# A change to a kernel

A Trainium2 kernel in raw Bass. Each change is traced through the code before it is run; then its result is given, and at the end why.

## The inputs

From the reference program:

~~~python
kernel_name = 'mk_gnn_preln_d2_gnn_r8_d3d61d'
~~~

The reference program's inputs, by name, type and shape:

~~~text
x: float32 [1250, 1024]
src: int32 [20000]
dst: int32 [20000]
edge_weight: float32 [20000]
L0_gnn_wenc: float32 [500, 1024]
L0_gnn_benc: float32 [500]
L0_gnn_wdec: float32 [1024, 500]
L0_gnn_bdec: float32 [1024]
L0_gnn_conv_weight: float32 [500, 500]
L0_gnn_lin_weight: float32 [500, 500]
L1_gnn_W: float32 [1024, 1024]
L1_gnn_b: float32 [1024]
~~~

## The kernel

This version passes the check below. Parts that the changes do not touch are left out, as marked.

~~~python
from contextlib import ExitStack
import concourse.bass as bass
from concourse import mybir
ALU = mybir.AluOpType
ACT = mybir.ActivationFunctionType
AX = mybir.AxisListType.X
F32 = mybir.dt.float32
F32R = mybir.dt.float32r
F16 = mybir.dt.float16
BF16 = mybir.dt.bfloat16
I32 = mybir.dt.int32
U32 = mybir.dt.uint32
NODES, D, F, EDGES = 1250, 1024, 500, 20000
P = 128
T = 10
KD = D // P
KF = 4
FP = KF * P
B = 2 * P
NB = 5
S = 500
NS = 3
W = 25
NW = NODES // W
WS = S // W
WC = W * T
SUB = 5
SD = W // SUB
KC = SD * T
ROWS = NODES // SD
EP = 125
RG = ROWS // EP
ALIGN = 16
ROW = 128
HC = EDGES // ALIGN // EP
CH = EDGES // EP
RING = 3
UNITS = 4
STG = 4
XBANKS = 6
LATE = 2
XRING = 6
WPARTS = 3
LAG = 3
SIGS = 4
FIRST = 6
ZRING = 9
AHEAD = 2
HSCALE = 1024.0
MAGIC = 12582912.0
EPS = 1e-5
KEY, SLO, W1, W2, W3 = range(5)
QS = ((0, 4), (4, 8), (8, 10))
W1_LOADS = 4
W1_CUTS = {(0, 0): (0, 1, 2, 3, 4), (0, 1): (5,), (0, 2): (6,), (0, 3): (7,)}
def tile_rows(t):
    return min(P, NODES - P * t)
def feat_rows(f):
    return min(P, F - P * f)
def block_cols(b):
    return min(B, NODES - B * b)
def agg_cols(n):
    return min(S, NODES - S * n)
def schedule():
    def turn(b):
        return [("t", b, q) for q in range(KD // 2)]
    def statistics(a, b):
        return [("stats", t) for t in range(a, b)] + [("scale", a, b)]
    def norms(b):
        return [("norm", 2 * b), ("norm", 2 * b + 1)]
    def encoder(b):
        return [("e", b, f) for f in range(KF)]
    def mix(*lists):
        return [s for _, _, s in sorted(((j + 0.5) / len(l), i, s) for i, l in enumerate(lists) for j, s in enumerate(l))]
    cut_we = [("cut", "we", k) for k in range(KD)]
    cut_wc = [("cut", "wc", k) for k in range(KF)]
    cut_wl = [("cut", "wl", k) for k in range(KF)]
    steps = [("stats", 0), ("starts",), ("stats", 1), ("scale", 0, 2)] + norms(0) + turn(0) + [("lo", *s) for s in turn(0)] + cut_we
    dense = encoder(0)[:2] + statistics(2, 4) + norms(1) + encoder(0)[2:] + turn(1) + [("edges",)]
    for b in range(1, NB - 1):
        dense += mix(statistics(2 * b + 2, 2 * b + 4) + norms(b + 1), encoder(b)[:2]) + turn(b + 1)
        if b == NB - 2:
            dense += [("load", "wc")]
        dense += encoder(b)[2:]
    dense += mix(encoder(NB - 1), cut_wc) + [("load", "wl")]
    dense += [("g", t) for t in range(5)] + mix(cut_wl, [("g", t) for t in range(5, T)]) + [("swl", 0, f) for f in range(KF)]
    cost = {"e": 1.1, "g": 2.0, "swl": 1.5}
    stream = [(0, ("hot", 0)), (0, ("hot", 1))]
    for w in range(NW):
        stream += [(w, ("win", w))]
        if w == WS + STG:
            stream += [(w, ("raw", 0))]
        if w + 2 < NW:
            stream += [(w, ("hot", w + 2))]
    begin = dense.index(("edges",)) + 1
    total, spent, late = sum(cost.get(s[0], 0.0) for s in dense[begin:]), 0.0, []
    for i, s in enumerate(dense + [("end",)]):
        while stream and i >= begin and (stream[0][0] * total <= spent * NW or s[0] == "end"):
            if stream[0][1] == ("hot", 0):
                steps += [("lo", *g) for g in late]
                late = []
            steps += [stream.pop(0)[1]]
            if len(late) > LAG:
                steps += [("lo", *late.pop(0))]
        if s[0] != "end":
            steps += [s]
            if i >= begin:
                spent += cost.get(s[0], 0.0)
        if s[0] in ("e", "g", "t", "edges"):
            late += [s]
        if len(late) > LAG:
            steps += [("lo", *late.pop(0))]
    steps += [("lo", *g) for g in late]
    turned = [("c", t, q) for t in range(T) for q in range(len(QS))]
    steps += [("general",)]
    for n in range(NS):
        if n:
            steps += [("swl", n, f) for f in range(KF)]
        units = [("unit", n, k) for k in range(T)]
        steps += units[:AHEAD]
        for k in range(T):
            steps += units[k + AHEAD:k + AHEAD + 1]
            if turned and (n == 0 and k > 1 or n == 1):
                steps += [turned.pop(0) for _ in range(2) if turned]
                if not turned:
                    steps += [("load", "wd")]
# ... lines 127 to 151 left out
def build(nc, x, edge_rows, heads_dst, nat_src, nat_dst, nat_w,
          wenc, benc, wdec, wconv, wlin, w1, b1, out):
    adj = nc.dram_tensor("adj_scratch", (P, NW, WC), F32).ap()
    rest = nc.dram_tensor("rest_scratch", (P, T, NODES), F16).ap()
    STEPS = schedule()
    banks_of, before_in_bank, accs, his, last, turns = {}, {}, {}, {}, {}, {}
    def bank_for(g, first, n):
        i = turns.get((first, n), 0)
        turns[first, n] = i + 1
        banks_of[g] = first + i % n
        before_in_bank[g] = last.get(banks_of[g])
        last[banks_of[g]] = g
    dense = (0, XBANKS)
# ... lines 165 to 171 left out
        elif s[0] in ("t", "e", "g", "z", "bias", "edges"):
            bank_for(s, *dense)
        elif s[0] in ("p", "o"):
# ... lines 175 to 183 left out
    with ExitStack() as ctx:
        base = (nc.sbuf_base + 31) // 32 * 32
        def at(name, shape, dt, off):
            n = 1
            for s in shape[1:]:
                n *= s
            assert base + off + n * (2 if dt in (F16, BF16) else 4) <= nc.sbuf_usable_end, name
            return nc.alloc_sbuf_tensor_at(name, shape, dt, offset=base + off)
        def sem(name):
            return ctx.enter_context(nc.semaphore(name))
        top = [0]
        def small(name, shape, dt):
            n = 1
            for s in shape[1:]:
                n *= s
            off = top[0]
            top[0] += (n * (2 if dt in (F16, BF16) else 4) + 31) // 32 * 32
            return at(name, shape, dt, off)
# ... lines 202 to 209 left out
        ident16 = small("ident16", [128, 128], F16)
        identb = small("identb", [128, 128], BF16)
        lane = small("lane", [128, 128], F32)
        pcol = small("pcol", [128, 1], F32)
# ... lines 214 to 216 left out
        stats = small("stats", [P, 2, 2, 6], F32)
        mv = small("mv", [P, T, 2], F32)
# ... lines 219 to 223 left out
        dis = small("dis", [P, T], F32)
# ... lines 225 to 227 left out
        csum = small("csum", [P, T], F32)
        cb = small("cb", [P, T], F32)
        minus_half = small("minus_half", [P, 2], F32)
        epsc = small("epsc", [P, 1], F32)
        wbase = small("wbase", [EP, RG], F32)
# ... lines 233 to 237 left out
        R_HT = (top[0] + 31) // 32 * 32
        R_C = R_HT + 40000
        R_H0T = R_HT + 65536 + 4 * B * ZRING
        R_STG = R_H0T + 32768
        R_RAW = R_STG + 4000 + SIGS * B * 4
        R_G = R_RAW + 20000
        R_OX = R_G + 40960
        R_X = R_OX + (RING * SUB * (256 + 8 * KC) + 31) // 32 * 32
        R_END = R_X + 4 * 4096
# ... lines 247 to 249 left out
        h0T = [[at(f"h0T{b}{i}", [P, KD, B], F32R, R_H0T + 16384 * b + 8192 * i) for i in range(2)] for b in range(2)]
# ... lines 251 to 254 left out
        we = [at(f"we{i}", [P, KD, F], F32R, R_G + 16000 * i) for i in range(2)]
        h0 = [at(f"h0_{i}", [P, D], F32, R_X + 4096 * i if i < 4 else R_G + 32768 + 4096 * (i - 4)) for i in range(XRING)]
        edges = at("edges", [EP, RG, 3, ROW], I32, R_RAW)
        er = [at(f"er{i}", [EP, RG, ROW], F32, R_RAW + 3072 + 1024 * i) for i in range(5)]
        fld = at("fld", [EP, 5, RG, ROW], BF16, R_RAW + 3072 + 1024 * 5)
# ... lines 260 to 262 left out
        before = at("before", [EP, HC, ROWS], F16, R_C)
        wc = [at(f"wc{i}", [P, KF, F], F32R, R_X + 8000 * i) for i in range(2)]
        g_ = [at(f"g{i}", [P, T, F], F32R, R_G + 20000 * i) for i in range(2)]
        wl = [at(f"wl{i}", [P, KF, F], F32R, R_H0T + 8000 * i) for i in range(2)]
        units = [at(f"unit{i}", [P, UNITS, S], F32R, R_H0T + 16384 + 8000 * i) for i in range(2)]
# ... lines 268 to 273 left out
        raw = at("raw", [P, WS, T, W], F32, R_RAW)
# ... lines 275 to 286 left out
        cut_of = {
            "we": (at("we_raw", [P, KD, F], F32, R_G + 16000), we),
            "wc": (at("wc_raw", [P, KF, F], F32, R_X + 8000), wc),
            "wl": (at("wl_raw", [P, KF, F], F32, R_H0T + 8000), wl),
            "wd": (at("wd_raw", [P, KF, D], F32, R_C), wd),
            "w1": (at("w1_raw", [P, KD, D], F32, R_HT + 32768), w1s),
        }
        bank = [ctx.enter_context(nc.psum_tensor(f"bank{i}", [128, 512], F32)) for i in range(8)]
# ... lines 295 to 297 left out
        rows_in = sem("rows_in")
# ... lines 299 to 302 left out
        we_in = [sem(f"we_in{i}") for i in range(2)]
# ... lines 304 to 309 left out
        iotas = sem("iotas")
        idents = sem("idents")
        vec = sem("vec")
# ... lines 313 to 326 left out
        acc_ready = sem("acc_ready")
# ... lines 328 to 330 left out
        cut_ready = {n: sem(f"{n}_ready") for n in ("we", "wc", "wl", "wd", "w1")}
        sig_ready = sem("sig_ready")
        mv_ready = sem("mv_ready")
        std_ready = sem("std_ready")
        var_ready = sem("var_ready")
        power_ready = sem("power_ready")
        deg_parts = sem("deg_parts")
        deg_sums = sem("deg_sums")
        dsq_ready = sem("dsq_ready")
        rstd_ready = sem("rstd_ready")
        relu_ready = sem("relu_ready")
        wl_used = sem("wl_used")
        unit_hi = sem("unit_hi")
# ... lines 344 to 361 left out
        def acc_done(eng, g):
            eng.wait_ge(acc_ready, accs[g] + 1)
        def hi_done(eng, g):
            eng.wait_ge(hi_ready, his[g] + 1)
        def read_done(eng, g):
            eng.wait_ge(bank_free, accs[g] + 1)
        def cut_done(eng, name, k):
            eng.wait_ge(cut_ready[name], k + 1)
        def cut_lo(eng, ops, s):
            raw_w, parts = cut_of[s[1]]
            eng.wait_ge(cut_hi, cuts[s] + 1)
            ops.tensor_tensor(parts[1][:, s[2], :], raw_w[:, s[2], :], parts[0][:, s[2], :].bitcast(F32),
                              ALU.subtract).then_inc(cut_ready[s[1]], 1)
        def loaded(eng, name, k):
            done = {"w1": w1_in[k * W1_LOADS // KD], "we": we_in[k * 2 // KD]}.get(name) or cut_in[name]
            eng.wait_ge(done, 16)
        def z_free(eng, b, k):
            i = b * KD + k - ZRING
            if i >= 0:
                acc_done(eng, ("o", 2 * (i // KD) + 1, 1))
        @block.sync
        def _(sp):
            def rows(a, t):
                return a[P * t:P * t + tile_rows(t), :]
            def load_raw(n, done):
                sp.dma_start(raw[:, 0:agg_cols(n) // W, :, :].rearrange("p w s d -> p w (s d)"),
                             adj[:, WS * n:WS * n + agg_cols(n) // W, :]).then_inc(done, 16)
            sp.dma_start(heads_i[:], heads_dst).then_inc(heads_in, 16)
            for t in range(XRING):
                sp.dma_start(h0[t][0:tile_rows(t), :], rows(x, t)).then_inc(x_in[t], 16)
                if t in (1, 3):
                    ks = slice(KD // 4 * (t - 1), KD // 4 * (t + 1))
                    sp.dma_start(cut_of["we"][0][:, ks, :], wenc.rearrange("(k p) f -> p k f", p=P)[:, ks, :]).then_inc(we_in[t // 2], 16)
            sp.dma_start(benc_c[:], benc).then_inc(benc_in, 16)
            for s in STEPS:
                if s[0] == "win":
                    w = s[1]
                    sp.wait_ge(stage_ready, w + 1)
                    sp.dma_start(adj[:, w, :], stage[:, w % STG, :]).then_inc(stage_out[w % STG], 16)
# ... lines 401 to 414 left out
                elif s[0] == "t" and s[2] == KD // 2 - 1:
                    acc_done(sp, s)
                    for t in range(2 * s[1] + XRING, min(2 * s[1] + XRING + 2, T)):
                        sp.dma_start(h0[t % XRING][0:tile_rows(t), :], rows(x, t)).then_inc(x_in[t], 16)
                elif s == ("load", "wc"):
                    acc_done(sp, ("t", NB - 1, KD // 2 - 1))
                    sp.dma_start(cut_of["wc"][0][:], wconv.rearrange("(k p) f -> p k f", p=P)).then_inc(cut_in["wc"], 16)
                elif s == ("load", "wl"):
                    acc_done(sp, ("e", NB - 1, KF - 1))
                    sp.dma_start(cut_of["wl"][0][:], wlin.rearrange("(k p) f -> p k f", p=P)).then_inc(cut_in["wl"], 16)
                elif s == ("load", "w1"):
                    acc_done(sp, ("p", T - 1, 1))
                    for i in range(W1_LOADS):
                        ks = slice(KD * i // W1_LOADS, KD * (i + 1) // W1_LOADS)
                        sp.dma_start(cut_of["w1"][0][:, ks, :],
                                     w1.rearrange("(k p) f -> p k f", p=P)[:, ks, :]).then_inc(w1_in[i], 16)
                elif s[0] == "raw":
                    n = s[1]
# ... lines 433 to 451 left out
                elif s[0] == "layer1":
                    read_done(sp, ("p", T - 1, 1))
                    m = sp.value_load(missed[0:1, 0:1], min_val=0, max_val=1)
                    with sp.If(m != 0):
                        for b in range(NB):
                            if b:
                                sp.wait_ge(rest_used, b)
                            sp.dma_start(a2_rest[:, :, 0:block_cols(b)], rest[:, :, B * b:B * b + block_cols(b)]).then_inc(rest_in, 16)
                            sp.wait_ge(rest_in, 16 * (b + 1))
                        acc_done(sp, ("bias",))
                        for b in range(NB):
                            if b:
                                acc_done(sp, ("z", b - 1, KD - 1))
                            sp.dma_start(a2_rest[:, :, 0:block_cols(b)], rest[:, :, B * b:B * b + block_cols(b)]).then_inc(rest_in, 16)
                            sp.wait_ge(rest_in, 16 * (NB + b + 1))
                    sp.wait_ge(stage_ready, NW)
                elif s[0] == "o":
# ... lines 469 to 479 left out
        def _(pool):
            def iota(o, pattern, first, step):
                nc.gpsimd.iota(o, pattern, base=first, channel_multiplier=step,
                               allow_small_or_imprecise_dtypes=True).then_inc(iotas, 1)
            iota(lane[:], [[1, 128]], 0, 0)
            iota(pcol[:], [[0, 1]], 0, 1)
            iota(firsts[:], [[SD, ROWS]], 0, 0)
            iota(wbase[:], [[-SD * EP, RG]], 0, -SD)
            iota(iota_s[:], [[1, 128]], 0, 0)
            iota(iota_k[:], [[1, WC]], 1, 0)
            nc.gpsimd.memset(epsc[:], EPS).then_inc(iotas, 1)
            nc.gpsimd.memset(ones[:], 1.0).then_inc(iotas, 1)
            nc.gpsimd.memset(ones16[:], 1.0).then_inc(iotas, 1)
            nc.gpsimd.memset(mv[:], 1.0).then_inc(iotas, 1)
            nc.gpsimd.memset(minus_half[:], -0.5).then_inc(iotas, 1)
            pool.wait_ge(iotas, 11)
            nc.gpsimd.memset(hT[0][96:128, KF - 1, :].bitcast(F32), 1.0).then_inc(bias_rows, 1)
            nc.gpsimd.memset(hT[1][96:128, KF - 1, :].bitcast(F32), 0.0).then_inc(bias_rows, 1)
            pool.wait_ge(bias_rows, 2)
            pool.wait_ge(starts_ready, 1)
            for j in range(RG):
                nc.gpsimd.indirect_dma_start(edges[:, j, :, :].rearrange("p f e -> p (f e)"), None, edge_rows,
                                             bass.IndirectOffsetOnAxis(ap=start[:, j:j + 1], axis=0)).then_inc(rows_in, 16)
            pool.wait_ge(iotas, 11)
            for s in STEPS:
                if s[0] == "scale":
                    t0, t1 = s[1:]
                    pool.wait_ge(var_ready, t0 // 2 + 1)
                    nc.gpsimd.tensor_tensor(std[:, t0:t1], dis[:, t0:t1], minus_half[:, 0:t1 - t0], ALU.pow).then_inc(power_ready, 1)
                elif s[0] == "general":
                    pool.wait_ge(missed_ready, 1)
                    m = pool.value_load(missed[0:1, 0:1], min_val=0, max_val=1)
                    with pool.If(m != 0):
                        pool.wait_ge(stage_ready, NW)
                        nc.gpsimd.memset(dacc[:], 0.0).then_inc(gen_deg, 1)
                        with pool.Fori(0, NW) as w:
                            pool.wait_ge(gen_deg, w + 1)
                            pool.wait_ge(gen_stage, 3 * w + 3)
                            nc.gpsimd.tensor_tensor(dacc[:], dacc[:], stage[:, 1, :], ALU.add).then_inc(gen_deg, 1)
                        pool.wait_ge(gen_deg, NW + 1)
                    pool.wait_ge(stage_ready, NW)
                elif s[0] == "o":
                    t = s[1]
                    n = tile_rows(t)
                    pool.wait_ge(bt_ready, t + 1)
                    pool.wait_ge(h1_ready, T)
                    nc.gpsimd.tensor_tensor(x1[t][0:n, :], x1[t][0:n, :], bt[0:n, :], ALU.add).then_inc(xo_ready, 1)
        @block.scalar
        def _(act):
            act.wait_ge(iotas, 11)
            for s in STEPS:
                if s[0] == "norm":
                    t = s[1]
                    n = tile_rows(t)
                    act.wait_ge(rstd_ready, t // 2 + 1)
                    nc.scalar.activation(h0[t % XRING][0:n, :], h0[t % XRING][0:n, :], ACT.Relu, bias=nbias[0:n, t:t + 1],
                                         scale=rstd[0:n, t:t + 1]).then_inc(relu_ready, 1)
                elif s[0] == "roots1":
                    t = s[1]
                    n = tile_rows(t)
                    act.wait_ge(mv_ready, T + t + 1)
                    nc.scalar.activation(std[0:n, t:t + 1], mv[0:n, t:t + 1, 1], ACT.Sqrt, bias=epsc[0:n, :]).then_inc(std_ready, 1)
                elif s[0] == "degrees":
                    act.wait_ge(deg_sums, 1)
                    nc.scalar.activation(dsq[:], deg[:], ACT.Sqrt).then_inc(dsq_ready, 1)
                elif s[0] == "cut":
                    raw_w, parts = cut_of[s[1]]
                    loaded(act, s[1], s[2])
                    if s[1:] == ("w1", 0):
                        act.wait_ge(h1_ready, T)
                    nc.scalar.copy(parts[0][:, s[2], :], raw_w[:, s[2], :]).then_inc(cut_hi, 1)
                elif s[0] == "t":
                    b, q = s[1:]
# ... lines 553 to 556 left out
                    nc.scalar.copy(h0T[b % 2][0][:, 2 * q:2 * q + 2, 0:n],
                                   bank[banks_of[s]][:, 0:2 * B].rearrange("p (k n) -> p k n", k=2)[:, :, 0:n]).then_inc(hi_ready, 1)
                elif s[0] == "e":
                    b, f = s[1:]
# ... lines 561 to 569 left out
                    nc.scalar.activation(sig[0:m, i, 0:n], bank[banks_of[s]][0:m, 0:n], ACT.Sigmoid,
                                         bias=benc_c[0:m, f:f + 1]).then_inc(sig_ready, 1)
                elif s[0] == "g":
                    t = s[1]
                    n = tile_rows(t)
                    acc_done(act, s)
                    nc.scalar.copy(g_[0][0:n, t, :], bank[banks_of[s]][0:n, 0:F]).then_inc(hi_ready, 1)
                elif s[0] == "edges":
                    act.wait_ge(cap_acc, 1)
                    for o, i, c in ((kkey[:], 0, 0), (skey[:], 0, ROWS), (wq[:, :, 0, :], 1, 0), (wq[:, :, 1, :], 1, ROWS)):
                        ins = nc.scalar.copy(o, wbank[i][:, c:c + ROWS].unsqueeze(2).broadcast_to([128, ROWS, 2]))
                    ins.then_inc(cols_ready, 1)
                elif s[0] == "win":
                    w = s[1]
                    act.wait_ge(pair_used, w + 1)
                    o = wbank[w % 2][:, 0:2 * WC].rearrange("p (i c s d) -> p c i s d", i=SUB, c=2, s=T)
                    nc.scalar.copy(cnt[:, :, W * w:W * w + W].rearrange("p s (i d) -> p i s d", i=SUB), o[:, 0]).then_inc(cnt_ready, 1)
                    if w >= STG:
                        act.wait_ge(stage_out[w % STG], 16 * (w // STG))
                    nc.scalar.copy(stage[:, w % STG, :].rearrange("p (s i d) -> p i s d", s=T, i=SUB), o[:, 1]).then_inc(stage_ready, 1)
                elif s[0] == "general":
                    act.wait_ge(missed_ready, 1)
                    m = act.value_load(missed[0:1, 0:1], min_val=0, max_val=1)
                    with act.If(m != 0):
# ... lines 594 to 596 left out
                        with act.Fori(0, NW) as w:
                            act.wait_ge(gen_used, CH * w + CH + 1)
                            act.wait_ge(gen_deg, w + 1)
                            nc.scalar.copy(stage[:, 0, :], wbank[0][:, WC:2 * WC]).then_inc(gen_stage, 1)
                            nc.scalar.copy(cnt[:, :, bass.ds(w * W, W)],
                                           wbank[0][:, 0:WC].rearrange("p (s d) -> p s d", d=W)).then_inc(gen_stage, 1)
                            nc.scalar.copy(stage[:, 1, :], wbank[0][:, 0:WC]).then_inc(gen_stage, 1)
                            act.wait_ge(gen_stage, 3 * w + 3)
                            act.dma_start(adj[:, bass.ds(w, 1), :], stage[:, 0:1, :]).then_inc(gen_out, 16)
                            act.wait_ge(gen_out, 16 * w + 16)
                        with act.Fori(0, NW) as w:
                            act.wait_ge(gen_rest, 2 * w + 2)
                            act.dma_start(rest[:, :, bass.ds(w * W, W)], rest16[1][:].rearrange("p (t d) -> p t d", d=W)).then_inc(gen_out, 16)
                            act.wait_ge(gen_out, 16 * NW + 16 * w + 16)
                        act.wait_ge(gen_rest, 2 * NW)
# ... lines 612 to 641 left out
                elif s[0] == "z":
                    b, k = s[1:]
                    acc_done(act, s)
                    z_free(act, b, k)
                    nc.scalar.copy(z[0][:, (b * KD + k) % ZRING, 0:block_cols(b)], bank[banks_of[s]][:, 0:block_cols(b)]).then_inc(hi_ready, 1)
                elif s[0] == "o":
                    t = s[1]
# ... lines 649 to 651 left out
                    if t >= 1:
                        act.wait_ge(xo_ready, t)
                    nc.scalar.activation(bt[0:n, :], b1_bc[0:n, :], ACT.Copy, scale=cb[0:n, t:t + 1]).then_inc(bt_ready, 1)
        @block.vector
        def _(dve):
            chain = [0]
            v = nc.vector
            def link(ins):
                chain[0] += 1
                ins.then_inc(vec, 1)
                dve.wait_ge(vec, chain[0])
            def divide(o, tmp, a, n):
                link(v.tensor_scalar(tmp, a, 1.0 / n, -(n - 1) / (2.0 * n), ALU.mult, ALU.add))
                link(v.tensor_scalar(o, tmp, MAGIC, MAGIC, ALU.add, ALU.subtract))
            def statistics(t, src, n, rows):
                for i in range(2):
                    if n > 1 and i == 0:
                        dve.wait_ge(mv_ready, n - 1)
                    ins = v.bn_stats(stats[0:rows, t % 2, i, :], src[:, 512 * i:512 * (i + 1)])
                link(ins)
                v.bn_aggr(mv[0:rows, t, :], stats[0:rows, t % 2, :, :].rearrange("p a b -> p (a b)")).then_inc(mv_ready, 1)
            def norm1(t):
                n = tile_rows(t)
                dve.wait_ge(mv_ready, T + t + 1)
                dve.wait_ge(std_ready, t + 1)
                r, m = rstd[0:n, t:t + 1], nbias[0:n, t:t + 1]
                link(v.reciprocal(r, std[0:n, t:t + 1]))
                link(v.tensor_tensor(r, r, dis_s[0:n, t:t + 1], ALU.mult))
                v.scalar_tensor_tensor(m, mv[0:n, t, 0:1], -1.0, r, ALU.mult, ALU.mult).then_inc(rstd_ready, 1)
            dve.wait_ge(iotas, 11)
            v.tensor_scalar(ident16[:], lane[:], pcol[:], None, ALU.is_equal)
            v.tensor_scalar(identb[:], lane[:], pcol[:], None, ALU.is_equal)
            v.tensor_scalar(ident[:], lane[:], pcol[:], None, ALU.is_equal).then_inc(idents, 1)
            dve.wait_ge(idents, 1)
            dve.wait_ge(heads_in, 16)
            link(v.tensor_copy(heads[:], heads_i[:]))
            for c in range(HC):
                ins = v.tensor_scalar(before[:, c, :], firsts[:], heads[:, c:c + 1], None, ALU.is_gt)
            ins.then_inc(before_ready, 1)
            for s in STEPS:
# ... lines 692 to 694 left out
                    dve.wait_ge(x_in[t], 16)
                    statistics(t, h0[t % XRING][0:n, :], t, n)
                elif s[0] == "starts":
                    dve.wait_ge(starts_acc, 1)
                    link(v.tensor_scalar(start_f[:], wbank[1][0:EP, 2 * ROWS + 2:2 * ROWS + 2 + RG], -1.0, 0.0, ALU.add, ALU.max))
                    v.tensor_copy(start[:], start_f[:]).then_inc(starts_ready, 1)
                elif s[0] == "scale":
                    t0, t1 = s[1:]
                    dve.wait_ge(mv_ready, t1)
                    y, q, var = std[:, t0:t1], dsq[:, t0:t1], dis[:, t0:t1]
                    v.tensor_scalar(var, mv[:, t0:t1, 1], EPS, None, ALU.add).then_inc(var_ready, 1)
                    dve.wait_ge(power_ready, t0 // 2 + 1)
                    link(v.scalar_tensor_tensor(q, y, -0.5, y, ALU.mult, ALU.mult))
                    link(v.tensor_tensor(q, q, var, ALU.mult))
                    link(v.scalar_tensor_tensor(rstd[:, t0:t1], q, 1.5, y, ALU.add, ALU.mult))
                    v.scalar_tensor_tensor(nbias[:, t0:t1], mv[:, t0:t1, 0], -1.0, rstd[:, t0:t1], ALU.mult, ALU.mult).then_inc(rstd_ready, 1)
                elif s[0] == "cut":
                    cut_lo(dve, v, s)
                elif s[0] == "edges":
                    dve.wait_ge(rows_in, 16 * RG)
                    wt = edges[:, :, 2, :].bitcast(F32)
                    sf, df, a, b, r = [e[:] for e in er]
                    f = [fld[:, i, :, :] for i in range(5)]
                    v.tensor_copy(sf, edges[:, :, 0, :])
                    link(v.tensor_copy(f[W1], wt))
                    v.tensor_copy(df, edges[:, :, 1, :])
                    link(v.tensor_tensor(r, wt, f[W1], ALU.subtract))
                    link(v.tensor_scalar(a, sf, 1.0 / P, -(P - 1) / (2.0 * P), ALU.mult, ALU.add))
                    v.tensor_copy(f[W2], r)
                    link(v.tensor_scalar(b, a, MAGIC, MAGIC, ALU.add, ALU.subtract))
                    v.tensor_tensor(f[W3], r, f[W2], ALU.subtract)
                    v.scalar_tensor_tensor(f[SLO], b, -float(P), sf, ALU.mult, ALU.add)
                    link(v.tensor_tensor(df, df, wbase[:].unsqueeze(2).broadcast_to([EP, RG, ROW]), ALU.add))
                    link(v.tensor_scalar(a, df, 0.0, None, ALU.is_ge))
                    link(v.scalar_tensor_tensor(sf, df, float(SD), a, ALU.is_lt, ALU.mult))
                    v.tensor_reduce(cap[:], sf.rearrange("p g e -> p (g e)"), AX, ALU.add)
                    link(v.scalar_tensor_tensor(a, b, float(SD), df, ALU.mult, ALU.add))
                    v.scalar_tensor_tensor(f[KEY], a, 1.0, sf, ALU.add, ALU.mult).then_inc(fields_ready, 1)
                elif s == ("lo", "edges"):
                    s = s[1:]
                    acc_done(dve, s)
                    v.tensor_copy(wq[:, :, 2, :], bank[banks_of[s]][:, 0:ROWS].unsqueeze(2).broadcast_to([128, ROWS, 2])).then_inc(bank_free, 1)
                    dve.wait_ge(cols_ready, 1)
                    v.tensor_scalar(missed[:], wbank[0][0:1, 2 * ROWS:2 * ROWS + 1], float(EDGES), None, ALU.is_lt).then_inc(missed_ready, 1)
                elif s[0] == "hot":
                    w = s[1]
# ... lines 741 to 747 left out
                    v.tensor_tensor(key, places, kkey[:, ws, :].unsqueeze(2).broadcast_to([128, SUB, KC // 2, 2]),
                                    ALU.is_equal).then_inc(key_ready, 1)
                    v.tensor_tensor(o_src[:, r, :, :].rearrange("p w (c i) -> p w c i", i=2), lanes,
                                    skey[:, ws, :].unsqueeze(2).broadcast_to([128, SUB, 64, 2]), ALU.is_equal)
                    dve.wait_ge(key_ready, w + 1)
                    shape = [128, SUB, WPARTS, KC // 2, 2]
                    v.tensor_tensor(o_key[:, r, :, 1:, :].rearrange("p w n (c i) -> p w n c i", i=2), key.unsqueeze(2).broadcast_to(shape),
                                    wq[:, ws, :, :].unsqueeze(3).broadcast_to(shape), ALU.mult).then_inc(pair_ready, 1)
                elif s[:2] == ("lo", "t"):
                    s = s[1:]
# ... lines 758 to 783 left out
                        def glink(ins):
                            n[0] += 1
                            ins.then_inc(gen_fields, 1)
                            dve.wait_ge(gen_fields, n[0])
# ... lines 788 to 801 left out
                        def keyed(m_, rel, hi_, width):
                            v.tensor_scalar(a, rel, 0.0, None, ALU.is_ge).then_inc(gen_fields, 1)
                            dve.wait_ge(gen_fields, m_ + 1)
                            v.scalar_tensor_tensor(a, rel, float(width), a, ALU.is_lt, ALU.mult).then_inc(gen_fields, 1)
                            dve.wait_ge(gen_fields, m_ + 2)
                            v.scalar_tensor_tensor(d_, hi_, float(width), rel, ALU.mult, ALU.add).then_inc(gen_fields, 1)
                            dve.wait_ge(gen_fields, m_ + 3)
                            v.scalar_tensor_tensor(key, d_, 1.0, a, ALU.add, ALU.mult).then_inc(gen_fields, 1)
# ... lines 810 to 938 left out
        def _(pe):
            def take(g):
                if before_in_bank[g] is not None:
                    read_done(pe, before_in_bank[g])
                elif banks_of[g] >= XBANKS:
                    pe.wait_ge(stage_ready, NW)
                return bank[banks_of[g]]
            def product(o, lhs, rhs, first, last):
                pe.matmul(o, lhs[0], rhs[0], start=first, stop=False, skip_group_check=True)
                pe.matmul(o, lhs[0], rhs[1], start=False, stop=False, skip_group_check=True)
                return pe.matmul(o, lhs[1], rhs[0], start=False, stop=last, skip_group_check=True)
# ... lines 950 to 965 left out
            def layer1(parts):
                for s in STEPS[STEPS.index(("layer1",)) + 1:]:
                    if s[0] == "bias":
# ... lines 969 to 976 left out
                        if len(parts) > 1:
                            for b in range(NB):
# ... lines 979 to 985 left out
                                if b < NB - 1:
                                    ins.then_inc(rest_used, 1)
                        ins.then_inc(acc_ready, 1)
                    elif s[0] == "z":
                        b, f = s[1:]
# ... lines 991 to 998 left out
                        else:
                            ins = layer1_z(take(s)[:, 0:c], b, f, range(T), parts)
                        ins.then_inc(acc_ready, 1)
                    elif s[0] == "o":
                        t = s[1]
# ... lines 1004 to 1007 left out
                        for i, k in [(i, k) for k in range(KD) for i in range(2)] if t == 0 else [(i, k) for i in range(2) for k in range(KD)]:
                            cut_done(pe, "w1", k)
                            slot = (t // 2 * KD + k) % ZRING
                            ins = product(os[i], [z[j][:, slot, c:c + n] for j in range(2)],
                                          [w1s[j][:, k, 512 * i:512 * (i + 1)] for j in range(2)], k == 0, k == KD - 1)
                            if k == KD - 1:
                                ins.then_inc(acc_ready, 1)
            pe.wait_ge(before_ready, 1)
            for j in range(RG):
                for c in range(HC):
                    ins = pe.matmul(wbank[1][0:EP, 2 * ROWS + 2 + j:2 * ROWS + 3 + j], before[:, c, EP * j:EP * (j + 1)], ones16[0:EP, :],
                                    start=(j == 0 and c == 0), stop=(c == HC - 1), skip_group_check=True)
            ins.then_inc(starts_acc, 1)
            for s in STEPS:
                if s[0] == "edges":
                    pe.wait_ge(fields_ready, 1)
                    for i, (o, c) in enumerate(((wbank[0], 0), (wbank[0], ROWS), (wbank[1], 0), (wbank[1], ROWS), (take(s), 0))):
# ... lines 1025 to 1027 left out
                        if i == 3:
                            ins.then_inc(fields_turned, 1)
                    ins.then_inc(acc_ready, 1)
                    pe.matmul(wbank[0][0:1, 2 * ROWS:2 * ROWS + 1], cap[:], ones[0:EP, 0:1], start=False, stop=True,
                              skip_group_check=True).then_inc(cap_acc, 1)
# ... lines 1033 to 1043 left out
                        ins = pe.matmul(o[:, KC:2 * KC], o_src[:, r, i, :], o_key[:, r, i, 3, :], start=False, stop=(i == SUB - 1),
                                        skip_group_check=True)
                    ins.then_inc(pair_used, 1)
                elif s[0] == "t":
                    b, q = s[1:]
                    o = take(s)
                    pe.wait_ge(relu_ready, 2 * b + 2)
                    for i in range(2):
                        for j in range(2):
                            k, t = 2 * q + i, 2 * b + j
                            n = tile_rows(t)
                            ins = pe.transpose(o[:, B * i + P * j:B * i + P * j + n], h0[t % XRING][0:n, 128 * k:128 * (k + 1)],
                                               ident[0:n, 0:n])
                    ins.then_inc(acc_ready, 1)
                elif s[0] == "e":
                    b, f = s[1:]
                    m, c = feat_rows(f), block_cols(b)
                    o = take(s)[0:m, 0:c]
                    read_done(pe, ("t", b, KD // 2 - 1))
                    for k in range(KD):
                        cut_done(pe, "we", k)
                        ins = product(o, [we[i][:, k, P * f:P * f + m] for i in range(2)],
                                      [h0T[b % 2][i][:, k, 0:c] for i in range(2)], k == 0, k == KD - 1)
                    ins.then_inc(acc_ready, 1)
                elif s[0] == "g":
                    t = s[1]
                    n = tile_rows(t)
                    o = take(s)[0:n, 0:F]
                    read_done(pe, ("e", t // 2, KF - 1))
                    for k in range(KF):
                        cut_done(pe, "wc", k)
                        r = feat_rows(k)
                        ins = product(o, [hT[i][0:r, k, P * t:P * t + n] for i in range(2)],
                                      [wc[i][0:r, k, :] for i in range(2)], k == 0, k == KF - 1)
                    ins.then_inc(acc_ready, 1)
                elif s[0] == "general":
                    pe.wait_ge(missed_ready, 1)
                    m = pe.value_load(missed[0:1, 0:1], min_val=0, max_val=1)
                    with pe.If(m != 0):
                        def pair(k, first):
                            pe.wait_ge(gen_pair, k + 1)
                            key, o = gen_key[:], wbank[0]
                            pe.matmul(o[:, 0:WC], gen_src[0][:], key, start=first, stop=False, skip_group_check=True)
                            for part in gen_src[1:]:
                                ins = pe.matmul(o[:, WC:2 * WC], part[:], key, start=False, stop=False, skip_group_check=True)
                            ins.then_inc(gen_used, 1)
                        def counted(k, first):
                            pe.wait_ge(gen_pair, k + NW * CH + 1)
                            pe.matmul(wbank[0][:, 0:WC], gen_src[0][:], gen_key[:], start=first, stop=False,
                                      skip_group_check=True).then_inc(gen_used, 1)
# ... lines 1094 to 1164 left out
def kernel(**inputs):
# ... lines 1166 to 1169 left out
    def rows(v, pad):
        v = np.concatenate([v, np.full(ROW + ALIGN, pad, v.dtype)]).view(np.int32)
        return np.lib.stride_tricks.sliding_window_view(v, ROW)[0:EDGES + ALIGN:ALIGN]
    def natural(v):
        return np.ascontiguousarray(v.reshape(EP, CH))
    def padded(v):
        return np.ascontiguousarray(np.concatenate([v, np.zeros((FP - len(v), *v.shape[1:]), v.dtype)]))
# ... lines 1177 to 1188 left out
    args = [nc.dram_tensor(n, v.shape, mybir.dt.from_np(v.dtype), kind="ExternalInput").ap() for n, v in arrays.items()]
    out = nc.dram_tensor("out", (NODES, D), F32, kind="ExternalOutput").ap()
# ... lines 1191 to 1194 left out
~~~

## The check

Each version is built for the chip and then run in the instruction-level simulator with its race detector on. The run must end, and the outputs must be finite and agree with the reference within bounds. A version can fail by a data race, a semaphore race, a deadlock, NaN or inf, wrong values, a read of memory that it has not written, or a refusal by the build. The simulator fills memory that was never written with NaN and refuses most reads of bytes that still belong to an earlier tile.

## Change 1, to the kernel above

~~~diff
--- before.py
+++ after.py
@@ -41,11 +41,13 @@
 LATE = 2
 XRING = 6
 WPARTS = 3
-LAG = 3
+LAG = 2
 SIGS = 4
 FIRST = 6
 ZRING = 9
 AHEAD = 2
+OPEN = 4.0
+PAIR = 2
 HSCALE = 1024.0
 MAGIC = 12582912.0
 EPS = 1e-5
@@ -64,8 +66,8 @@
 def schedule():
     def turn(b):
         return [("t", b, q) for q in range(KD // 2)]
-    def statistics(a, b):
-        return [("stats", t) for t in range(a, b)] + [("scale", a, b)]
+    def statistics(b):
+        return [("stats", 2 * b), ("stats", 2 * b + 1), ("var", 2 * b, 2 * b + 2), ("scale", 2 * b, 2 * b + 2)]
     def norms(b):
         return [("norm", 2 * b), ("norm", 2 * b + 1)]
     def encoder(b):
@@ -75,25 +77,36 @@
     cut_we = [("cut", "we", k) for k in range(KD)]
     cut_wc = [("cut", "wc", k) for k in range(KF)]
     cut_wl = [("cut", "wl", k) for k in range(KF)]
-    steps = [("stats", 0), ("starts",), ("stats", 1), ("scale", 0, 2)] + norms(0) + turn(0) + [("lo", *s) for s in turn(0)] + cut_we
-    dense = encoder(0)[:2] + statistics(2, 4) + norms(1) + encoder(0)[2:] + turn(1) + [("edges",)]
-    for b in range(1, NB - 1):
-        dense += mix(statistics(2 * b + 2, 2 * b + 4) + norms(b + 1), encoder(b)[:2]) + turn(b + 1)
+    opening = [("swl", 0, f) for f in range(KF)]
+    t0 = turn(0)
+    lo = [("lo", *s) for s in t0]
+    steps = statistics(0)[:3] + [("starts",), ("idents",)] + statistics(0)[3:] + norms(0) + statistics(1)[:3] + cut_we[:1]
+    steps += t0[:1] + statistics(1)[3:] + cut_we[1:2] + t0[1:2] + lo[:2] + cut_we[2:3] + t0[2:] + cut_we[3:4] + lo[2:]
+    steps += cut_we[4:6] + norms(1)[:1] + cut_we[6:] + norms(1)[1:] + [("parts",)]
+    dense = encoder(0)[:PAIR] + [("fields",)] + turn(1) + statistics(2) + norms(2) + encoder(0)[PAIR:] + [("edges",)]
+    for b in range(1, NB):
+        e = encoder(b)
+        dense += e[:1] + (turn(b + 1) if b + 1 < NB else [])
         if b == NB - 2:
             dense += [("load", "wc")]
-        dense += encoder(b)[2:]
-    dense += mix(encoder(NB - 1), cut_wc) + [("load", "wl")]
-    dense += [("g", t) for t in range(5)] + mix(cut_wl, [("g", t) for t in range(5, T)]) + [("swl", 0, f) for f in range(KF)]
-    cost = {"e": 1.1, "g": 2.0, "swl": 1.5}
+        if b + 2 < NB:
+            dense += mix(e[1:], statistics(b + 2) + norms(b + 2))
+        elif b + 1 < NB:
+            dense += e[1:]
+        else:
+            dense += e[1:2] + mix(e[2:], cut_wc)
+    dense += [("load", "wl")] + [("g", t) for t in range(4)] + mix(cut_wl, [("g", t) for t in range(4, T)]) + opening[:2]
+    def due(w):
+        return w + OPEN * (NW - w) / NW
     stream = [(0, ("hot", 0)), (0, ("hot", 1))]
     for w in range(NW):
-        stream += [(w, ("win", w))]
+        stream += [(due(w), ("win", w))]
         if w == WS + STG:
-            stream += [(w, ("raw", 0))]
+            stream += [(due(w), ("raw", 0))]
         if w + 2 < NW:
-            stream += [(w, ("hot", w + 2))]
+            stream += [(due(w), ("hot", w + 2))]
     begin = dense.index(("edges",)) + 1
-    total, spent, late = sum(cost.get(s[0], 0.0) for s in dense[begin:]), 0.0, []
+    total, spent, late = sum(s[0] in ("e", "g", "swl") for s in dense[begin:]), 0, []
     for i, s in enumerate(dense + [("end",)]):
         while stream and i >= begin and (stream[0][0] * total <= spent * NW or s[0] == "end"):
             if stream[0][1] == ("hot", 0):
@@ -105,7 +118,7 @@
         if s[0] != "end":
             steps += [s]
             if i >= begin:
-                spent += cost.get(s[0], 0.0)
+                spent += s[0] in ("e", "g", "swl")
         if s[0] in ("e", "g", "t", "edges"):
             late += [s]
         if len(late) > LAG:
@@ -117,7 +130,7 @@
         if n:
             steps += [("swl", n, f) for f in range(KF)]
         units = [("unit", n, k) for k in range(T)]
-        steps += units[:AHEAD]
+        steps += units[:AHEAD] + (opening[2:] if n == 0 else [])
         for k in range(T):
             steps += units[k + AHEAD:k + AHEAD + 1]
             if turned and (n == 0 and k > 1 or n == 1):
@@ -334,6 +347,7 @@
         std_ready = sem("std_ready")
         var_ready = sem("var_ready")
         power_ready = sem("power_ready")
+        parts_ready = sem("parts_ready")
         deg_parts = sem("deg_parts")
         deg_sums = sem("deg_sums")
         dsq_ready = sem("dsq_ready")
@@ -389,9 +403,10 @@
             sp.dma_start(heads_i[:], heads_dst).then_inc(heads_in, 16)
             for t in range(XRING):
                 sp.dma_start(h0[t][0:tile_rows(t), :], rows(x, t)).then_inc(x_in[t], 16)
-                if t in (1, 3):
-                    ks = slice(KD // 4 * (t - 1), KD // 4 * (t + 1))
-                    sp.dma_start(cut_of["we"][0][:, ks, :], wenc.rearrange("(k p) f -> p k f", p=P)[:, ks, :]).then_inc(we_in[t // 2], 16)
+                if t == 3:
+                    for i in range(2):
+                        ks = slice(KD // 2 * i, KD // 2 * (i + 1))
+                        sp.dma_start(cut_of["we"][0][:, ks, :], wenc.rearrange("(k p) f -> p k f", p=P)[:, ks, :]).then_inc(we_in[i], 16)
             sp.dma_start(benc_c[:], benc).then_inc(benc_in, 16)
             for s in STEPS:
                 if s[0] == "win":
@@ -484,25 +499,25 @@
             iota(lane[:], [[1, 128]], 0, 0)
             iota(pcol[:], [[0, 1]], 0, 1)
             iota(firsts[:], [[SD, ROWS]], 0, 0)
+            nc.gpsimd.memset(mv[:], 1.0).then_inc(iotas, 1)
             iota(wbase[:], [[-SD * EP, RG]], 0, -SD)
             iota(iota_s[:], [[1, 128]], 0, 0)
             iota(iota_k[:], [[1, WC]], 1, 0)
             nc.gpsimd.memset(epsc[:], EPS).then_inc(iotas, 1)
             nc.gpsimd.memset(ones[:], 1.0).then_inc(iotas, 1)
             nc.gpsimd.memset(ones16[:], 1.0).then_inc(iotas, 1)
-            nc.gpsimd.memset(mv[:], 1.0).then_inc(iotas, 1)
             nc.gpsimd.memset(minus_half[:], -0.5).then_inc(iotas, 1)
             pool.wait_ge(iotas, 11)
             nc.gpsimd.memset(hT[0][96:128, KF - 1, :].bitcast(F32), 1.0).then_inc(bias_rows, 1)
             nc.gpsimd.memset(hT[1][96:128, KF - 1, :].bitcast(F32), 0.0).then_inc(bias_rows, 1)
             pool.wait_ge(bias_rows, 2)
-            pool.wait_ge(starts_ready, 1)
-            for j in range(RG):
-                nc.gpsimd.indirect_dma_start(edges[:, j, :, :].rearrange("p f e -> p (f e)"), None, edge_rows,
-                                             bass.IndirectOffsetOnAxis(ap=start[:, j:j + 1], axis=0)).then_inc(rows_in, 16)
-            pool.wait_ge(iotas, 11)
             for s in STEPS:
-                if s[0] == "scale":
+                if s[0] == "starts":
+                    pool.wait_ge(starts_ready, 1)
+                    for j in range(RG):
+                        nc.gpsimd.indirect_dma_start(edges[:, j, :, :].rearrange("p f e -> p (f e)"), None, edge_rows,
+                                                     bass.IndirectOffsetOnAxis(ap=start[:, j:j + 1], axis=0)).then_inc(rows_in, 16)
+                elif s[0] == "var":
                     t0, t1 = s[1:]
                     pool.wait_ge(var_ready, t0 // 2 + 1)
                     nc.gpsimd.tensor_tensor(std[:, t0:t1], dis[:, t0:t1], minus_half[:, 0:t1 - t0], ALU.pow).then_inc(power_ready, 1)
@@ -527,6 +542,7 @@
         @block.scalar
         def _(act):
             act.wait_ge(iotas, 11)
+            nc.scalar.activation(csum[:, 0:1], epsc[:], ACT.Sigmoid)
             for s in STEPS:
                 if s[0] == "norm":
                     t = s[1]
@@ -574,6 +590,13 @@
                     n = tile_rows(t)
                     acc_done(act, s)
                     nc.scalar.copy(g_[0][0:n, t, :], bank[banks_of[s]][0:n, 0:F]).then_inc(hi_ready, 1)
+                elif s[0] == "parts":
+                    act.wait_ge(rows_in, 16 * RG)
+                    sf, df, a = [e[:] for e in er[0:3]]
+                    nc.scalar.copy(fld[:, W1, :, :], edges[:, :, 2, :].bitcast(F32))
+                    nc.scalar.activation(a, edges[:, :, 0, :], ACT.Copy, bias=-(P - 1) / (2.0 * P), scale=1.0 / P)
+                    nc.scalar.copy(df, edges[:, :, 1, :])
+                    nc.scalar.copy(sf, edges[:, :, 0, :]).then_inc(parts_ready, 1)
                 elif s[0] == "edges":
                     act.wait_ge(cap_acc, 1)
                     for o, i, c in ((kkey[:], 0, 0), (skey[:], 0, ROWS), (wq[:, :, 0, :], 1, 0), (wq[:, :, 1, :], 1, ROWS)):
@@ -678,11 +701,9 @@
                 link(v.reciprocal(r, std[0:n, t:t + 1]))
                 link(v.tensor_tensor(r, r, dis_s[0:n, t:t + 1], ALU.mult))
                 v.scalar_tensor_tensor(m, mv[0:n, t, 0:1], -1.0, r, ALU.mult, ALU.mult).then_inc(rstd_ready, 1)
-            dve.wait_ge(iotas, 11)
-            v.tensor_scalar(ident16[:], lane[:], pcol[:], None, ALU.is_equal)
-            v.tensor_scalar(identb[:], lane[:], pcol[:], None, ALU.is_equal)
+            dve.wait_ge(iotas, 2)
             v.tensor_scalar(ident[:], lane[:], pcol[:], None, ALU.is_equal).then_inc(idents, 1)
-            dve.wait_ge(idents, 1)
+            dve.wait_ge(iotas, 4)
             dve.wait_ge(heads_in, 16)
             link(v.tensor_copy(heads[:], heads_i[:]))
             for c in range(HC):
@@ -698,11 +719,18 @@
                     dve.wait_ge(starts_acc, 1)
                     link(v.tensor_scalar(start_f[:], wbank[1][0:EP, 2 * ROWS + 2:2 * ROWS + 2 + RG], -1.0, 0.0, ALU.add, ALU.max))
                     v.tensor_copy(start[:], start_f[:]).then_inc(starts_ready, 1)
+                elif s[0] == "idents":
+                    dve.wait_ge(iotas, 11)
+                    v.tensor_scalar(ident16[:], lane[:], pcol[:], None, ALU.is_equal)
+                    v.tensor_scalar(identb[:], lane[:], pcol[:], None, ALU.is_equal).then_inc(idents, 1)
+                elif s[0] == "var":
+                    t0, t1 = s[1:]
+                    dve.wait_ge(iotas, 11)
+                    dve.wait_ge(mv_ready, t1)
+                    v.tensor_scalar(dis[:, t0:t1], mv[:, t0:t1, 1], EPS, None, ALU.add).then_inc(var_ready, 1)
                 elif s[0] == "scale":
                     t0, t1 = s[1:]
-                    dve.wait_ge(mv_ready, t1)
                     y, q, var = std[:, t0:t1], dsq[:, t0:t1], dis[:, t0:t1]
-                    v.tensor_scalar(var, mv[:, t0:t1, 1], EPS, None, ALU.add).then_inc(var_ready, 1)
                     dve.wait_ge(power_ready, t0 // 2 + 1)
                     link(v.scalar_tensor_tensor(q, y, -0.5, y, ALU.mult, ALU.mult))
                     link(v.tensor_tensor(q, q, var, ALU.mult))
@@ -710,21 +738,17 @@
                     v.scalar_tensor_tensor(nbias[:, t0:t1], mv[:, t0:t1, 0], -1.0, rstd[:, t0:t1], ALU.mult, ALU.mult).then_inc(rstd_ready, 1)
                 elif s[0] == "cut":
                     cut_lo(dve, v, s)
-                elif s[0] == "edges":
-                    dve.wait_ge(rows_in, 16 * RG)
+                elif s[0] == "fields":
+                    dve.wait_ge(parts_ready, 1)
                     wt = edges[:, :, 2, :].bitcast(F32)
                     sf, df, a, b, r = [e[:] for e in er]
                     f = [fld[:, i, :, :] for i in range(5)]
-                    v.tensor_copy(sf, edges[:, :, 0, :])
-                    link(v.tensor_copy(f[W1], wt))
-                    v.tensor_copy(df, edges[:, :, 1, :])
-                    link(v.tensor_tensor(r, wt, f[W1], ALU.subtract))
-                    link(v.tensor_scalar(a, sf, 1.0 / P, -(P - 1) / (2.0 * P), ALU.mult, ALU.add))
+                    v.tensor_tensor(r, wt, f[W1], ALU.subtract)
+                    link(v.tensor_scalar(b, a, MAGIC, MAGIC, ALU.add, ALU.subtract))
                     v.tensor_copy(f[W2], r)
-                    link(v.tensor_scalar(b, a, MAGIC, MAGIC, ALU.add, ALU.subtract))
+                    link(v.tensor_tensor(df, df, wbase[:].unsqueeze(2).broadcast_to([EP, RG, ROW]), ALU.add))
                     v.tensor_tensor(f[W3], r, f[W2], ALU.subtract)
                     v.scalar_tensor_tensor(f[SLO], b, -float(P), sf, ALU.mult, ALU.add)
-                    link(v.tensor_tensor(df, df, wbase[:].unsqueeze(2).broadcast_to([EP, RG, ROW]), ALU.add))
                     link(v.tensor_scalar(a, df, 0.0, None, ALU.is_ge))
                     link(v.scalar_tensor_tensor(sf, df, float(SD), a, ALU.is_lt, ALU.mult))
                     v.tensor_reduce(cap[:], sf.rearrange("p g e -> p (g e)"), AX, ALU.add)
@@ -1012,6 +1036,7 @@
                                           [w1s[j][:, k, 512 * i:512 * (i + 1)] for j in range(2)], k == 0, k == KD - 1)
                             if k == KD - 1:
                                 ins.then_inc(acc_ready, 1)
+            pe.wait_ge(iotas, 11)
             pe.wait_ge(before_ready, 1)
             for j in range(RG):
                 for c in range(HC):
@@ -1047,24 +1072,33 @@
                 elif s[0] == "t":
                     b, q = s[1:]
                     o = take(s)
-                    pe.wait_ge(relu_ready, 2 * b + 2)
-                    for i in range(2):
-                        for j in range(2):
-                            k, t = 2 * q + i, 2 * b + j
-                            n = tile_rows(t)
-                            ins = pe.transpose(o[:, B * i + P * j:B * i + P * j + n], h0[t % XRING][0:n, 128 * k:128 * (k + 1)],
+                    ahead = [(g, 0) for g in range(KD // 2)] if s == ("t", 0, 0) else []
+                    rest_of = [(q, 1)] if b == 0 else [(q, 0), (q, 1)]
+                    for g, j in ahead + rest_of:
+                        t = 2 * b + j
+                        n = tile_rows(t)
+                        pe.wait_ge(relu_ready, t + 1)
+                        into = bank[banks_of["t", b, g]]
+                        for i in range(2):
+                            k = 2 * g + i
+                            ins = pe.transpose(into[:, B * i + P * j:B * i + P * j + n], h0[t % XRING][0:n, 128 * k:128 * (k + 1)],
                                                ident[0:n, 0:n])
                     ins.then_inc(acc_ready, 1)
                 elif s[0] == "e":
                     b, f = s[1:]
-                    m, c = feat_rows(f), block_cols(b)
-                    o = take(s)[0:m, 0:c]
-                    read_done(pe, ("t", b, KD // 2 - 1))
-                    for k in range(KD):
+                    if b == 0 and f < PAIR:
+                        group = range(PAIR) if f == 0 else ()
+                    else:
+                        group = (f,)
+                    os = [take(("e", b, g))[0:feat_rows(g), 0:block_cols(b)] for g in group]
+                    for k in range(KD if group else 0):
+                        read_done(pe, ("t", b, k // 2))
                         cut_done(pe, "we", k)
-                        ins = product(o, [we[i][:, k, P * f:P * f + m] for i in range(2)],
-                                      [h0T[b % 2][i][:, k, 0:c] for i in range(2)], k == 0, k == KD - 1)
-                    ins.then_inc(acc_ready, 1)
+                        for o, g in zip(os, group):
+                            ins = product(o, [we[i][:, k, P * g:P * g + feat_rows(g)] for i in range(2)],
+                                          [h0T[b % 2][i][:, k, 0:block_cols(b)] for i in range(2)], k == 0, k == KD - 1)
+                            if k == KD - 1:
+                                ins.then_inc(acc_ready, 1)
                 elif s[0] == "g":
                     t = s[1]
                     n = tile_rows(t)
~~~

### Trace

1. The hunks, in order.
- Constants: LAG 3 to 2; OPEN and PAIR are new.
- `schedule`: statistics gain a "var" step; steps "idents", "parts" and "fields" are new; t0 steps, cuts, los and norms(1) are interleaved; turns move; window due times shift; swl(0,2) and swl(0,3) move behind two units.
- Semaphore `parts_ready`. SP loads both `we` halves after x tile 3.
- Pool: the mv memset becomes iota increment 4; the edge gather sits at "starts"; pow sits at "var".
- ACT: a Sigmoid into `csum[:, 0:1]`; "parts" writes fld W1, a, df and sf.
- DVE: waits iotas 2 and 4; ident16/identb move to "idents"; "var" is split off; "fields" is shortened.
- PE: waits iotas 11; tile 0 is transposed ahead into four banks; e(0,0) and e(0,1) run as one group.

2. Is any block of statistics lost or late? statistics(0), (1), (2) precede e(0,2); loop trips b=1 and b=2 emit blocks 3 and 4. That covers tiles 0 to 9. turn(2) follows e(1,0), with norms(2) already emitted; turn(3) is in trip 2, norms(3) in trip 1; turn(4) in trip 3, norms(4) in trip 2. PE waits `relu_ready, t + 1`, and ACT emits norms in tile order, so the counts name the right tiles.

3. Does DVE start too early on `iotas`? Pool order is lane 1, pcol 2, firsts 3, mv 4. `dve.wait_ge(iotas, 2)` covers ident's operands; 4 covers firsts for `before` and the mv memset ahead of bn_aggr. Could increment 2 arrive while pcol is unfinished? The Trainium skill's GPSIMD page warns that cores run apart, but an instruction completes only when all eight are done, and its queue is FIFO, so completion of a later one implies each core passed the earlier one. wbase is read in "fields", after `dve.wait_ge(iotas, 11)` in "idents". ones16 on PE gets its own `pe.wait_ge(iotas, 11)`. Closed for the operands printed.

4. The identities: ident precedes before_ready's increment in DVE order, and PE waits that before any transpose. identb now precedes fields_ready, which PE waits at "edges". ident16 belongs to later consumers whose lines are left out; in DVE's stream it precedes all the los and hots. `idents` now reaches 2 from one engine; any wait for 1 is met by ident alone.

5. Can the opening deadlock? DVE: stats0, stats1, var0, starts, idents, scale0, stats2, stats3, var1, cut0, scale1, cut1, lo00, lo01, cut2, cut3, lo02, lo03, cut4 to cut7. Pool: var0 (var_ready 1, power_ready 1), the gather after starts_ready 1, var1. PE: the starts products, which need before_ready and iotas 11, then t(0,0). ACT: norm0, norm1, cut0, t00, cut1, t01, cut2, t02, t03, cut3, and on. Every wait points to an earlier step. ACT's cut0 waits `we_in[0]`, whose DMA SP issues without a wait. No cycle appears.

6. The var/scale split: var waits `mv_ready, t1` = 2 and then 4, writes `dis[:, t0:t1]`, and increments var_ready. Pool reads exactly those columns. scale waits power_ready 1, 2 and so on, which implies var's write landed before `link(v.tensor_tensor(q, q, var, ...))`. statistics for t=2 reuses stats slot 0 after mv_ready 1, the aggregation of tile 0. All five blocks repeat this.

7. The ahead transposes: t(0,0..3) are the first groups in `dense = (0, XBANKS)`, so they get banks 0 to 3 with no predecessor, and writing banks 1 to 3 before their own `take` meets no older reader. At s=("t",0,0) the pairs are (0,0),(1,0),(2,0),(3,0),(0,1): tile 0 everywhere, then tile 1 into bank 0, then acc 1. t(0,3) adds tile 1 to bank 3, then acc 4. Does ACT read bank 0 while PE still writes it? PE's later writes go to banks 1 to 3. The column halves are disjoint, and a transpose overwrites, so cleared bits do no harm. SP reloads slots 0 and 1 after acc of t(0,3), behind every read of tiles 0 and 1.

8. The pair e(0,0)/e(0,1): banks 4 and 5, both first uses. For each k, PE waits `read_done` of t(0, k//2) and the cut, then runs both products. Are the increments in accs order? At k=7 g=0 increments, then g=1; the steps are adjacent among the acc steps. The e(0,1) step gets `group = ()`, `range(0)`, so nothing runs twice. For other f the group is one. Slot reuse `h0T[b % 2]`: turn(2) comes after e(0,3) in PE order; ACT's guard lines are left out.

9. LAG 2: does PE ever wait on a lo that DVE reaches only after something PE does later? t(1,3) is popped once e(0,2) and e(0,3) have joined `late`, before "edges". For b=2, t(2,3) is popped after e(1,1) and e(1,2), before e(2,0). turn(4) behaves likewise in trip 3. `late` is FIFO, so bank_free stays in accs order. ("hot", 0) is due at 0 and flushes the edges lo first, so wq exists before it is multiplied.

10. "parts": ACT waits `rows_in, 16 * RG` = 32, so both gathers are complete. It writes fld W1 (bf16), a = src/128 - 63.5/128, df and sf; the last one increments parts_ready. ScalarE is FIFO, so 1 covers all four. int32 input is converted, with fp32 exact for node numbers. The affine is a single rounding, while the nearest rounding tie is 0.5/128 away, so b keeps its integer. The Copy takes an immediate bias and scale, which ACTIVATE accepts.

11. "fields" hazards: r and b are done at the first link. W2 and df+wbase are done at the second, before W3 reads W2 and is_ge reads df. The is_ge overwrites a after b's link. Its own link also retires SLO's read of sf, ahead of `sf = (df < SD) * a`. cap follows a link, and KEY follows the link of the second a. The removed copies and links are covered by ACT's writes.

12. The Sigmoid: epsc is written by iota 11's wait. `csum` column 0 gets a value nobody needs; a later writer of csum, in lines left out, overwrites it. Is that ordered? The instruction has no increment, but every ACT increment that DVE or PE waits for comes behind it in a FIFO engine, and dozens precede layer 1.

13. Stream and memory: counted steps after "edges" are 16 e, 10 g and 2 swl, total 28. due(49) = 49.08, and "end" drains the rest. `wc` loads over h0 slots after t(4,3); `wl` over h0T after e(4,3); g_ over `we` after all e. swl(0,2) and swl(0,3) sit behind unit(0,0) and unit(0,1). Their PE, bank and unit lines are left out, as is the consuming step; nothing printed orders a unit behind a swl.

14. Nothing found survives. The riskiest new access is the early write of banks 1 to 3 by tile 0's transposes; it is closed by the bank assignment giving those groups no predecessor and by `ins.then_inc(acc_ready, 1)` after each bank's tile 1 half. The residue is the moved swl steps and the unprinted waits. The forecast is a pass.

Verdict before the run: it passes the check (chance of passing: 80 in 100).

### Result

The version passed the check. It also gave the right result on a Trainium2 chip.

## Why change 1 passed

A near version failed with a data race:

~~~text
RaceCondition: Single-core race (core 0)
WRITE(mv_64) without proper synchronization with prior op WRITE(mv_64) which is Pool instruction #15, but this WRITE is only synchronized with Pool instructions through #8.
Prior Instruction I-434 :  PL Memset out=[dt.float32@mv_64_set:[[20, 128], [1, 20]]] mode=Const constant=1065353216  update:S[iotas]++1
Current Instruction I-1406 : DVE BNStatsAggregate wait:S[vec]>=2 out=[dt.float32@mv_64_set:[[20, 128], [1, 2]]] in=[dt.float32@stats_63_set:[[24, 128], [1, 12]]]  update:S[mv_ready]++1
~~~

From that version to this one:

~~~diff
--- before.py
+++ after.py
@@ -500,4 +500,5 @@
             iota(pcol[:], [[0, 1]], 0, 1)
             iota(firsts[:], [[SD, ROWS]], 0, 0)
+            nc.gpsimd.memset(mv[:], 1.0).then_inc(iotas, 1)
             iota(wbase[:], [[-SD * EP, RG]], 0, -SD)
             iota(iota_s[:], [[1, 128]], 0, 0)
@@ -506,5 +507,4 @@
             nc.gpsimd.memset(ones[:], 1.0).then_inc(iotas, 1)
             nc.gpsimd.memset(ones16[:], 1.0).then_inc(iotas, 1)
-            nc.gpsimd.memset(mv[:], 1.0).then_inc(iotas, 1)
             nc.gpsimd.memset(minus_half[:], -0.5).then_inc(iotas, 1)
             pool.wait_ge(iotas, 11)
@@ -704,5 +704,5 @@
             dve.wait_ge(iotas, 2)
             v.tensor_scalar(ident[:], lane[:], pcol[:], None, ALU.is_equal).then_inc(idents, 1)
-            dve.wait_ge(iotas, 3)
+            dve.wait_ge(iotas, 4)
             dve.wait_ge(heads_in, 16)
             link(v.tensor_copy(heads[:], heads_i[:]))
~~~

DVE now begins after a partial count of `iotas`, so every buffer that it touches before its next `dve.wait_ge(iotas, 11)` needs its Pool producer inside that count. The easiest one to miss is a write: `v.bn_aggr(mv[0:rows, t, :], ...)` for tile 0 runs before "var" and "idents", and Pool fills all of `mv` with 1.0.

In this version the increments run lane 1, pcol 2, firsts 3, mv 4. `dve.wait_ge(iotas, 4)` therefore orders the memset before the aggregation.

In the near version the memset was the tenth increment and DVE waited for 3. The message agrees: the memset is Pool #15, and seven instructions earlier, #8, is `firsts`, the third increment. The DVE instruction named waits `S[vec]>=2`; link 1 is the heads copy and link 2 is tile 0's `bn_stats`, so it is tile 0's aggregation. The old kernel had the memset tenth too, but its DVE opened with `dve.wait_ge(iotas, 11)`.

The deciding rule, from the code and the message, is that a threshold on a counter shared by one in-order queue covers only the increments issued up to that number. A late memset could overwrite tile 0's mean and variance on a chip; that was not run.

The trace in hindsight. Step 3 decided it: its order "lane 1, pcol 2, firsts 3, mv 4" and its remark that 4 covers "the mv memset ahead of bn_aggr" name the same pair as the near version's message. The recounts hold: 32 for the gathers, 28 counted steps, 49.08 for the last window. Step 14 names the early transposes as the riskiest access, whereas the near version broke at `mv`.

Steps 4, 8, 12 and 13 lean in part on left-out lines: the ident16 consumers, the guards of ACT's copies, the later writer of `csum`, and the units' banks. The pass settles those doubts for the simulator, and the chip's right result agrees for the run made.

To carry over. When a full wait on a shared counter is cut to a smaller number, list every buffer that the engine reads or writes before its next full wait, memset targets included, and check that each producer's increment lies within the new number in issue order.
